# A change to a kernel

A Trainium2 kernel in raw Bass. Each change is traced through the code before it is run; then its result is given, and at the end why.

## The inputs

From the reference program:

~~~python
kernel_name = 'mk_macaron_d2_jaxref_r8_2c658b'
~~~

The reference program's inputs, by name, type and shape:

~~~text
L0_attn_x: float32 [8, 512, 128]
L0_attn_ln_gamma: float32 [128]
L0_attn_ln_beta: float32 [128]
L0_attn_in_proj_w: float32 [128, 512]
L0_attn_conv_w: float32 [256, 4]
L0_attn_conv_b: float32 [256]
L0_attn_x_proj_w: float32 [256, 40]
L0_attn_dt_proj_w: float32 [8, 256]
L0_attn_dt_proj_b: float32 [256]
L0_attn_A_log: float32 [256, 16]
L0_attn_D: float32 [256]
L0_attn_out_proj_w: float32 [256, 128]
L0_attn_glu_w: float32 [128, 256]
L0_attn_glu_b: float32 [256]
L0_ffn_W_gate: float32 [128, 8]
L0_ffn_W1: float32 [8, 128, 512]
L0_ffn_b1: float32 [8, 512]
L0_ffn_W2: float32 [8, 512, 128]
L0_ffn_b2: float32 [8, 128]
L1_attn_Wqkv: float32 [384, 128]
L1_attn_bqkv: float32 [384]
L1_attn_Wout: float32 [128, 128]
L1_attn_bout: float32 [128]
L1_ffn_w1s: float32 [128, 512]
L1_ffn_w2s: float32 [128, 512]
L1_ffn_w3s: float32 [512, 128]
L1_ffn_W1: float32 [8, 128, 512]
L1_ffn_W2: float32 [8, 128, 512]
L1_ffn_W3: float32 [8, 512, 128]
L1_ffn_Wg: float32 [128, 8]
~~~

## The kernel

This version passes the check below. Parts that the changes do not touch are left out, as marked.

~~~python
from contextlib import ExitStack
import numpy as np
import concourse.bass as bass
from concourse import mybir
F32 = mybir.dt.float32
F32R = mybir.dt.float32r
ALU = mybir.AluOpType
ACT = mybir.ActivationFunctionType
AX = mybir.AxisListType
NSEQ, SEQ, D = 8, 512, 128
P = 128
NT = SEQ // P
EPS = 1e-5
E = 8
HID = 512
HC = HID // P
# ... lines 17 to 26 left out
class Sems:
    def __init__(self, nc, ctx):
        self.nc, self.ctx = nc, ctx
        self.sem = {e: ctx.enter_context(nc.semaphore("done_" + e)) for e in ENGINES}
        self.at = {e: HEADROOM for e in ENGINES}
        self.started = False
    def dma(self, name, start):
        self.sem[name] = self.ctx.enter_context(self.nc.semaphore("dma_" + name))
        self.at[name] = start
class Steps:
    def __init__(self):
        self.steps = []
    def add(self, engine, name, emit, after=()):
        self.steps.append((engine, name, emit, after.split() if isinstance(after, str) else list(after), False))
    def dma(self, name, emit, after="", engine="sp"):
        self.steps.append((engine, name, emit, after.split(), True))
def run(nc, sems, before=None, loop=None, count=0, after=None):
    parts = [(p, n) for p, n in ((before, 1), (loop, count), (after, 1)) if p is not None]
    place, new, at = {}, [], dict(sems.at)
    per_part = []
    for part, n in parts:
        per, base = {}, {}
        looped = part is loop
        for engine, name, _, _, is_dma in part.steps:
            assert name not in place, name
            if is_dma:
                if name not in sems.sem:
                    sems.dma(name, 0 if engine == "pool" else HEADROOM)
                    at[name] = sems.at[name]
# ... lines 56 to 67 left out
    new_engines, sems.started = not sems.started, True
    def emit_all(part, n, per, engine, eng, i):
        waited = {}
        for who, name, emit, after_, is_dma in part.steps:
            if who != engine:
                continue
            for a in after_:
                what, _, lag = a.partition("@")
                s, k, looped, base = place[what]
# ... lines 77 to 85 left out
                eng.wait_ge(sems.sem[s], i * per[s] + value if inside else value)
            emit(eng, i).then_inc(sems.sem[name if is_dma else engine], 16 if is_dma else 1)
    def stream(engine):
        def body(eng):
            if new_engines:
                eng.sem_inc(sems.sem[engine], HEADROOM)
            if engine == "sp":
                for n in new:
                    eng.sem_inc(sems.sem[n], HEADROOM)
# ... lines 95 to 100 left out
            if engine == "sp":
                for part, _ in parts:
                    for s in part.steps:
                        if s[4]:
                            eng.wait_ge(sems.sem[s[1]], at[s[1]])
# ... lines 106 to 112 left out
    sems.at.update(at)
# ... lines 114 to 133 left out
def layernorm(st, n, src, dst, T, after, write_after=""):
# ... lines 135 to 154 left out
    return dict(stats=sb("stats", [P, NT, 6]), mv=sb("mv", [P, NT, 2]), sd=sb("sd", [P, NT]), rs=sb("rs", [P, NT]), tick=sb("tick", [P, 1]))
def transposes(out, src, ident, n=NT):
# ... lines 157 to 161 left out
def split_load(st, name, dram, raw, hi, lo, free=""):
# ... lines 163 to 165 left out
def three(eng, out, ahi, alo, bhi, blo, start, stop, skip=False):
    eng.matmul(out, ahi, bhi, start=start, stop=False, skip_group_check=skip)
    eng.matmul(out, ahi, blo, start=False, stop=False, skip_group_check=skip)
    return eng.matmul(out, alo, bhi, start=False, stop=stop, skip_group_check=skip)
def ffn(nc, sems, C, bank, xin, xout, w, gated):
    NE = E + 1 if gated else E
    NU = 2 if gated else 1
    with ExitStack() as ctx:
        def sb(name, shape, dt=F32):
            return ctx.enter_context(nc.sbuf_tensor(name + w["tag"], shape, dt))
        T = ln_tiles(sb)
        T["eps"] = C["eps"]
        up_hi = [sb(f"up_hi{u}", [P, NE, HID], F32R) for u in range(NU)]
        up_lo = [sb(f"up_lo{u}", [P, NE, HID], F32R) for u in range(NU)]
# ... lines 180 to 197 left out
        NR = 2
        gel = [sb(f"gel{r}", [P, SEQ]) for r in range(NR)] if gated else None
        hf = [sb(f"hf{r}", [P, SEQ]) for r in range(NR)]
        h_hi = [sb(f"h_hi{r}", [P, SEQ], F32R) for r in range(NR)]
        h_lo = [sb(f"h_lo{r}", [P, SEQ], F32R) for r in range(NR)]
        HB = bank[0:4]
        YB = bank[4:6]
        TB, GB = bank[6], bank[7]
        st = Steps()
# ... lines 207 to 271 left out
        pre = Steps()
        prep(pre, 0, 0, 0)
        pre.steps = [(a, b, c, d + ((["wg.lo"] + ([] if gated else ["b1"])) if b == "p0.gate" else []), f) for a, b, c, d, f in pre.steps]
        st.steps += pre.steps
        run(nc, sems, before=st)
        loop = Steps()
        for q in range(2):
# ... lines 279 to 304 left out
            def up(j, q=q):
                e, c = jobs[j]
                def emit(eng, i):
                    for u in range(NU):
                        s = slice(c * P, (c + 1) * P)
                        x = three(eng, HB[(j % nb) * NU + u][:], up_hi[u][:, e, s], up_lo[u][:, e, s], xT_hi[q][:], xT_lo[q][:], True, True)
                    return x
                name = f"h{q}.last" if j == len(jobs) - 1 else f"h{q}.{j}"
                main.add("pe", name, emit, px + " " + rd(j, nb))
                r = j % NR
                hn = name
                if gated:
                    main.add("act", f"g{q}.{j}", lambda eng, i: eng.activation(gel[r][:], HB[(j % nb) * NU][:], ACT.Gelu), hn + " " + nm("f", j, NR))
                    main.add("dve", f"f{q}.{j}", lambda eng, i: eng.tensor_tensor(hf[r][:], gel[r][:], HB[(j % nb) * NU + 1][:], ALU.mult), f"g{q}.{j} " + nm("l", j, NR))
                    main.add("act", f"i{q}.{j}", lambda eng, i: eng.copy(h_hi[r][:], hf[r][:]), f"f{q}.{j} " + nm("y", j, NR))
                else:
                    b = b1[:, e, c:c + 1]
                    main.add("act", f"f{q}.{j}", lambda eng, i: eng.activation(hf[r][:], HB[j % nb][:], ACT.Relu, bias=b), hn + " " + nm("l", j, NR))
                    main.add("act", f"i{q}.{j}", lambda eng, i: eng.activation(h_hi[r][:], HB[j % nb][:], ACT.Relu, bias=b), nm("y", j, NR))
                main.add("dve", f"l{q}.{j}", lambda eng, i: eng.tensor_tensor(h_lo[r][:], hf[r][:], h_hi[r][:].bitcast(F32), ALU.subtract), f"i{q}.{j} f{q}.{j} " + nm("y", j, NR))
            def rd(j, nb):
                return nm("f" if gated else "i", j, nb)
            def down(j, q=q):
                e, c = jobs[j]
                r = j % NR
                Y = YB[e % 2]
                def emit(eng, i):
                    for k in range(NT):
                        t = slice(k * P, (k + 1) * P)
                        x = three(eng, Y[:, t], h_hi[r][:, t], h_lo[r][:, t], dn_hi[:, e, c, :], dn_lo[:, e, c, :],
                                  c == 0 and k == 0, c == HC - 1 and k == NT - 1, skip=True)
                    return x
                free = ""
                if c == 0:
                    ee = e - 2
                    if ee >= 0:
                        free = f"a{q}.{ee}"
                    else:
                        ee = NE + ee
                        if NE % 2:
                            ee = NE - 1 if e % 2 == 0 else NE - 2
                        free = (f"acc{1 - q}.last" if ee == NE - 1 else f"a{1 - q}.{ee}") + ("@1" if q == 0 else "")
                main.add("pe", f"y{q}.{j}", emit, f"l{q}.{j} i{q}.{j} " + free)
                if c == HC - 1:
                    def accum(eng, i):
                        for k in range(NT):
                            x = eng.scalar_tensor_tensor(acc[q][:, k, :], Y[:, k * P:(k + 1) * P], mk[q][:, k, e:e + 1], acc[q][:, k, :], ALU.mult, ALU.add)
                        return x
                    prev = (f"acc{q}.x" + ("" if gated else f" b{q}.acc")) if e == 0 else f"a{q}.{e - 1}"
                    main.add("dve", f"acc{q}.last" if e == NE - 1 else f"a{q}.{e}", accum, f"y{q}.{j} {pn} " + prev)
            LEAD = 2
# ... lines 356 to 367 left out
        run(nc, sems, loop=loop, count=NSEQ // 2)
def consts(nc, sems, sb):
    C = dict(ident=sb("ident", [P, P]), eps=sb("eps", [P, 1]), one=sb("one", [P, 1]), pow2=sb("pow2", [P, E]))
    st = Steps()
    st.add("pool", "c.id0", lambda eng, i: eng.memset(C["ident"][:], 0.0))
    st.add("pool", "c.id", lambda eng, i: eng.affine_select(out=C["ident"][:], in_=C["ident"][:], compare_op=ALU.not_equal, fill=1.0,
                                                          base=0, pattern=[[-1, P]], channel_multiplier=1), "c.id0")
# ... lines 375 to 381 left out
    run(nc, sems, before=st)
    return C
def ffn0_weights(a):
    return dict(tag="_f0", up=[lambda e: a["L0_ffn_W1"][e]], down=lambda e: a["L0_ffn_W2"][e].rearrange("(c p) d -> p c d", p=P),
                gate=a["L0_ffn_W_gate"], b1=a["L0_ffn_b1"].rearrange("e (c p) -> (e c) p", p=P), b2=a["L0_ffn_b2"])
def ffn1_weights(a):
    def pick(shared, routed):
        return lambda e: a[routed][e] if e < E else a[shared]
    return dict(tag="_f1", up=[pick("L1_ffn_w1s", "L1_ffn_W1"), pick("L1_ffn_w2s", "L1_ffn_W2")],
                down=lambda e: pick("L1_ffn_w3s", "L1_ffn_W3")(e).rearrange("(c p) d -> p c d", p=P), gate=a["L1_ffn_Wg"])
def mamba(nc, sems, C, bank, xin, xout, a):
    with ExitStack() as ctx:
        def sb(name, shape, dt=F32):
            return ctx.enter_context(nc.sbuf_tensor(name + "_m", shape, dt))
        def two(name, shape, dt=F32):
            return [sb(name + str(p), shape, dt) for p in range(2)]
        T = ln_tiles(sb)
# ... lines 399 to 420 left out
        hT = sb("hT", [P, SEQ])
# ... lines 422 to 442 left out
        st = Steps()
        row = lambda ap: ap.rearrange("(h p) -> h p", p=P)
# ... lines 445 to 454 left out
        for k, (w, at, o0) in enumerate([(w_b, 0, RANK), (w_b, 32, RANK), (w_c, 0, RANK + NST), (w_c, 32, RANK + NST)]):
# ... lines 456 to 465 left out
        for k, off in enumerate((0, 32)):
            st.add("pool", f"z5{k}", lambda eng, i, off=off: eng.affine_select(
                out=sel_f[:], in_=sel_f[:], compare_op=ALU.not_equal, fill=1.0, base=-off, pattern=[[-1, NST], [0, P]],
                channel_multiplier=1), "z4" if k == 0 else "z50")
# ... lines 470 to 475 left out
                    x = eng.tensor_scalar(diag[:, h, k, :], C["ident"][:], conv_w[:, h, k:k + 1], None, ALU.mult)
            return x
        st.add("dve", "diag", taps, "mw7")
        def prep(st, par, ahead, q):
            n = f"p{q}"
            last = lambda name: "" if ahead == 0 else name
            back = "@1" if q == 1 else ""
# ... lines 483 to 492 left out
            for c in range(2 * NH):
                nm = f"{n}.in{c}"
                X = SX[(c + 1) % 2]
                before = f"{n}.h" if c < 2 else f"{n}.e{c - 2}"
                st.add("pe", nm, lambda eng, i, X=X, c=c: eng.matmul(X[:], w_in[:, c * P:(c + 1) * P], hT[:], start=True, stop=True),
                       before + f" {n}.h" + ("" if c else last(f" {prev}.v1{back}")))
                if c < NH:
                    st.add("act", f"{n}.e{c}", lambda eng, i, X=X, c=c: eng.copy(xi[:, c, TAPS - 1:], X[:]), nm + last(f" {prev}.conv{c}{back}"))
# ... lines 501 to 503 left out
            st.add("act", n + ".z1", lambda eng, i: eng.copy(T["actick"][:], C["eps"][:]), f"{n}.in3")
            for h in range(NH):
                X = SX[(h + 1) % 2]
# ... lines 507 to 520 left out
            st.add("act", n + ".dtr.s", lambda eng, i: eng.copy(dtr[:], SX[0][0:RANK, :]), n + ".dtr " + last(f"{prev}.dt1{back}"))
            for k, (w, dst) in enumerate(((w_b, bp), (w_c, cp))):
                X = SX[(k + 1) % 2]
                st.add("pe", f"{n}.bc{k}", proj(X, w, 64), f"{n}.u0 {n}.u1" + (f" {n}.dtr.s" if k else ""))
                st.add("act", f"{n}.sph{k}", lambda eng, i, X=X, dst=dst: eng.copy(dst[q][:], X[0:64, :]), f"{n}.bc{k} " + free)
                st.add("dve", f"{n}.spl{k}", lambda eng, i, X=X, dst=dst: eng.tensor_tensor(dst[q][32:64, :], X[32:64, :], dst[q][32:64, :].bitcast(F32), ALU.subtract),
                       f"{n}.sph{k}")
            for h in range(NH):
                X = SX[(h + 1) % 2]
# ... lines 530 to 532 left out
                vold = f" {n}.sp{h - 1}" if h else last(f" {prev}.sp1{back}")
# ... lines 534 to 538 left out
                st.add("dve", f"{n}.du{h}", lambda eng, i, h=h: eng.tensor_tensor(du[q][:, h, :], dt[q][:, h, :], u[q][:, h, :], ALU.mult), f"{n}.sp{h}")
        T["actick"] = sb("actick", [P, 1])
        pre = Steps()
        prep(pre, 0, 0, 0)
        needs = {"p0.h": ["cols"], "p0.in0": ["mw0"], "p0.u0": ["cols"], "p0.e0": ["z3"], "p0.conv0": ["diag"], "p0.dtr": ["mw1"],
                 "p0.bc0": ["mx0", "mx1", "mx2", "mx3"], "p0.dt0": ["mw2"], "p0.T": ["cols"], "p0.v0": ["cols"]}
        st.steps += [(e, nm, f, list(af) + needs.get(nm, []), d) for e, nm, f, af, d in pre.steps]
        run(nc, sems, before=st)
        loop = Steps()
        for q in range(2):
            main, side = Steps(), Steps()
# ... lines 550 to 552 left out
            def nm(kind, j, dj, total):
                k = j - dj
                return f"{kind}{q}.{k}" if k >= 0 else f"{kind}{1 - q}.{k + total}" + ("@1" if q == 0 else "")
# ... lines 556 to 560 left out
            def ysum(j, q=q):
                n, h = jobs[j]
                y_free = "" if n else (f"yd{1 - q}.{h}" + ("@1" if q == 0 else ""))
                main.add("pe", f"ys{q}.{j}", lambda eng, i: eng.matmul(SY[h][:], C["ident"][:], ph[j % 3][:], start=n == 0, stop=n == NST - 1,
                                                                    skip_group_check=True),
                         f"ph{q}.{j} " + y_free)
            for j, (n, h) in enumerate(jobs):
# ... lines 568 to 575 left out
                main.add("dve", f"db{q}.{j}", (lambda n, h, j, q: lambda eng, i: eng.tensor_tensor(db[j % 2][:], du[q][:, h, :], SB[n % 2][:], ALU.mult))(n, h, j, q),
                         f"bc{q}.{n}")
                main.add("dve", f"hs{q}.{j}", (lambda j: lambda eng, i: eng.tensor_tensor_scan(hs[j % 2][:], da[j % RA][:], db[j % 2][:], 0.0, ALU.mult, ALU.add))(j),
                         f"da{q}.{j} db{q}.{j}")
                main.add("dve", f"ph{q}.{j}", (lambda n, j: lambda eng, i: eng.tensor_tensor(ph[j % 3][:], hs[j % 2][:], SC[n % 2][:], ALU.mult))(n, j),
                         f"hs{q}.{j} " + nm("ys", j, 3, NJ))
# ... lines 582 to 585 left out
            for h in range(NH):
                main.add("dve", f"yd{q}.{h}", (lambda h, q: lambda eng, i: eng.scalar_tensor_tensor(y2[h][:], u[q][:, h, :], cols[:, DV + h:DV + h + 1], SY[h][:], ALU.mult, ALU.add))(h, q),
                         f"ys{q}.{NJ - NH + h} op{1 - q}{other}")
                main.add("dve", f"y2{q}.{h}", (lambda h, q: lambda eng, i: eng.tensor_tensor(y2[h][:], y2[h][:], sz[q][:, h, :], ALU.mult))(h, q), f"yd{q}.{h}")
# ... lines 590 to 594 left out
            main.add("act", f"gT{q}", lambda eng, i: eng.activation(gT[:], SB[0][:], ACT.Gelu), f"op{q} gl{1 - q}{other}")
# ... lines 596 to 602 left out
            for k2 in range(2):
# ... lines 604 to 606 left out
                main.add("dve", f"go{q}.{k2}", (lambda G, k2, q: lambda eng, i: eng.tensor_tensor(o[q][:, 2 * k2:2 * k2 + 2, :], G[:, :, 0:D], sg[:, 2 * k2:2 * k2 + 2, :], ALU.mult))(G, k2, q),
# ... lines 608 to 612 left out
            head = Steps()
            head.steps = main.steps[4:cut]
            loop.steps += main.steps[:4] + merge(head, side).steps + main.steps[cut:]
        fix = {"bc0.0": ["fin1@1", "gT1@1"], "bc1.0": ["fin0", "gT0"], "bc0.1": ["fin1@1"], "bc1.1": ["fin0"]}
        loop.steps = [(e, nm, f, list(af) + fix.get(nm, []), d) for e, nm, f, af, d in loop.steps]
        run(nc, sems, loop=loop, count=NSEQ // 2)
def attention(nc, sems, C, bank, xin, xout, a):
    NB = SEQ // QB
    KP = SEQ + 2 * PAD
    BB = 4
    HB = NB // 2
    VW = HG * HD + 1
    with ExitStack() as ctx:
        def sb(name, shape, dt=F32):
            return ctx.enter_context(nc.sbuf_tensor(name + "_a", shape, dt))
        T = ln_tiles(sb)
        T["eps"] = C["eps"]
# ... lines 630 to 639 left out
        two = lambda name, shape: [sb(name + str(p), shape) for p in range(2)]
        qd = [[sb(f"qd{p}{g}", [P, NB, HG, QB]) for g in range(HG)] for p in range(2)]
        kT = [[sb(f"kT{p}{g}", [P, KP]) for g in range(HG)] for p in range(2)]
        vb = two("vb", [KW, NB, HG, VW])
        s = two("s", [P, NB, KW])
        mx = two("mx", [P, NB])
        pT = [sb(f"pT{r}", [KW, BB, P]) for r in range(3)]
        rc = two("rc", [P, HB])
        o1 = two("o1", [P, HB, HG * HD])
        oT = sb("oT", [P, SEQ])
        o = two("o", [P, NT, D])
        BS, BT, BO, BZ, BX = bank[0:2], bank[2:4], bank[4], bank[5], bank[6:8]
        st = Steps()
# ... lines 653 to 665 left out
        st.add("pe", "bT", lambda eng, i: eng.transpose(BX[0][:, 0:2 * HG], b_rows[:], C["ident"][0:2 * HG, 0:2 * HG]), "mv0 mv1")
# ... lines 667 to 673 left out
        def quadrants(name, emit, after):
            for r in range(HG):
                last = r == HG - 1
                st.add("pool", name if last else f"{name}.{r}", lambda eng, i, r=r: emit(eng, r, slice(32 * r, 32 * r + 32)), after if r == 0 else f"{name}.{r - 1}")
        quadrants("m3", lambda eng, r, p: eng.affine_select(out=band[p, :], in_=band[p, :], compare_op=ALU.is_ge, fill=-1e30, base=0,
                                                          pattern=[[1, KW]], channel_multiplier=-1), "m2")
        quadrants("m4", lambda eng, r, p: eng.affine_select(out=band[p, :], in_=band[p, :], compare_op=ALU.is_ge, fill=-1e30, base=WIN - 1,
                                                          pattern=[[-1, KW]], channel_multiplier=1), "m3")
        quadrants("m5", lambda eng, r, p: eng.memset(own[p, HD * r:HD * r + HD], 1.0), "m4")
        quadrants("m6", lambda eng, r, p: eng.affine_select(out=fold[p, :], in_=fold[p, :], compare_op=ALU.not_equal, fill=1.0, base=0,
                                                          pattern=[[-1, QB]], channel_multiplier=1), "m5")
# ... lines 685 to 700 left out
        def prep(st, par, ahead, q):
            n = f"p{q}"
            last = lambda name: "" if ahead == 0 else name
            back = "@1" if q == 1 else ""
            prev = f"p{1 - q}"
            free = last(f"s.last{q}" + back)
            vfree = last(f"ot{q}.{HG - 1}.1" + back)
            st.dma(n + ".x", lambda eng, i: eng.dma_start(xp[:], tokens(xin, group_of(i, par, ahead))), last(f"{prev}.ln.out{back}"))
            layernorm(st, n + ".ln", xp, xn, T, n + ".x", last(f"{prev}.T{back}"))
            st.add("pe", n + ".T", transposes(BX[0], xn, C["ident"]), n + ".ln.out " + last(f"{prev}.v2{back}"))
            st.add("act", n + ".xT", lambda eng, i: eng.copy(xT[:, PAD:PAD + SEQ], BX[0][:]), n + ".T " + last(f"{prev}.vm3{back}"))
            units = [(w, g) for g in range(HG) for w in (0, 1)]
            readers = [n + ".xT", last(f"{prev}.v3{back}")]
            for k, (w, g) in enumerate(units):
                X = BX[k % 2]
                W = (w_q, w_k)[w]
                st.add("pe", f"{n}.m{k}", lambda eng, i, X=X, W=W, g=g: eng.matmul(X[:], W[:, g, :], xT[:, PAD:PAD + SEQ], start=True, stop=True),
                       f"{n}.xT {readers[k % 2]}")
                bias = b_cols[:, w * HG + g:w * HG + g + 1]
                if w == 0:
                    def evac(eng, i, X=X, g=g):
                        for r in range(HG):
                            p = slice(32 * r, 32 * r + 32)
# ... lines 724 to 730 left out
            for k in range(NB // 4):
                X = BX[k % 2]
                def vals(eng, i, X=X, k=k):
                    for j in range(4):
                        b = 4 * k + j
                        keys = slice(b * QB, b * QB + KW)
# ... lines 737 to 740 left out
                st.add("act", f"{n}.v{k}", lambda eng, i, X=X, k=k: eng.copy(vb[q][:, 4 * k:4 * k + 4, :, 0:VW - 1], X[0:KW, :].rearrange("p (b g c) -> p b g c", b=4, g=HG)),
                       f"{n}.vm{k} " + vfree)
                readers[k % 2] = f"{n}.v{k}"
        pre = Steps()
        prep(pre, 0, 0, 0)
        needs = {"p0.m0": ["mx0", "mx1", "m8"], "p0.e0": ["b_cols", "mq"], "p0.e1": ["b_cols", "m9"], "p0.vm0": ["mw0", "mw2", "v1", "m8"], "p0.v0": ["m9"]}
        st.steps += [(e, nm, f, list(af) + needs.get(nm, []), d) for e, nm, f, af, d in pre.steps]
        run(nc, sems, before=st)
        loop = Steps()
        scale = float(1.0 / np.sqrt(np.float32(HD)))
        for q in range(2):
            main, side = Steps(), Steps()
            w1 = "" if q else "@1"
            ready = f"p{q}.e6{w1} p{q}.e7{w1}"
            main.dma(f"ox{q}", (lambda q: lambda eng, i: eng.dma_start(o[q][:], tokens(xin, group_of(i, q))))(q), f"st{q}@1")
            def before(g, kind):
                return f"{kind.format(q=q, g=g - 1)}" if g else f"{kind.format(q=1 - q, g=HG - 1)}{w1}"
            def before2(g, kind):
                return kind.format(q=q, g=g - 2) if g >= 2 else kind.format(q=1 - q, g=HG + g - 2) + w1
            def scores(g, q=q):
                S, M = s[g % 2], mx[g % 2]
                for c in range(NB // BB):
                    X = BS[c % 2]
# ... lines 764 to 768 left out
                    prev = f"sm{q}.{g}.{c - 2}" if c >= 2 else before(g, "sm{q}.{g}." + str(c + 2))
                    name = f"s.last{q}" if (g, c) == (HG - 1, NB // BB - 1) else f"sc{q}.{g}.{c}"
                    main.add("pe", name, mm, f"{ready} {prev}")
                    main.add("dve", f"sm{q}.{g}.{c}", lambda eng, i, X=X, c=c: eng.scalar_tensor_tensor(
                        S[:, c * BB:(c + 1) * BB, :], X[:, 0:BB * KW].rearrange("p (b k) -> p b k", k=KW), scale, band[:, None, :].to_broadcast([P, BB, KW]), ALU.mult, ALU.add),
                        name + " " + before2(g, "pt{q}.{g}.3"))
                main.add("dve", f"mx{q}.{g}", lambda eng, i: eng.reduce_max(M[:], S[:], AX.X), f"sm{q}.{g}.3")
                main.add("dve", f"sb{q}.{g}", lambda eng, i: eng.tensor_tensor(S[:], S[:], M[:, :, None].to_broadcast([P, NB, KW]), ALU.subtract), f"mx{q}.{g}")
                main.add("act", f"ex{q}.{g}", lambda eng, i: eng.activation(S[:], S[:], ACT.Exp), f"sb{q}.{g}")
            def outputs(g, q=q):
                S = s[g % 2]
                for c in range(NB // BB):
                    k = g * (NB // BB) + c
                    X, W = BT[c % 2], pT[k % 3]
                    def tr(eng, i, X=X, c=c):
                        for j in range(BB):
                            x = eng.transpose(X[0:KW, j * P:(j + 1) * P], S[:, c * BB + j, :], C["ident"][:])
                        return x
                    prev = f"pe{q}.{g}.{c - 2}" if c >= 2 else before(g, "pe{q}.{g}." + str(c + 2))
                    main.add("pe", f"pt{q}.{g}.{c}", tr, f"ex{q}.{g} {prev} op{1 - q}.r{w1}")
                    kk = k - 3
                    old = f"pv{q}.{kk // 4}.{kk % 4}" if kk >= 0 else f"pv{1 - q}.{(kk + 16) // 4}.{(kk + 16) % 4}{w1}"
                    main.add("act", f"pe{q}.{g}.{c}", lambda eng, i, X=X, W=W: eng.copy(W[:].rearrange("p b q -> p (b q)"), X[0:KW, :]), f"pt{q}.{g}.{c} {old}")
                    h = c // 2
                    def pv(eng, i, W=W, c=c):
                        for j in range(BB):
                            b = c * BB + j
                            at = (b % HB) * VW
                            x = eng.matmul(BO[:, at:at + VW], W[:, j, :], vb[q][:, b, g, :], start=True, stop=True)
                        return x
                    bo = (f"on{q}.{g}.0" if h else before(g, "on{q}.{g}.1"))
                    main.add("pe", f"pv{q}.{g}.{c}", pv, f"pe{q}.{g}.{c} {bo}")
                    if c % 2:
                        O = BO[:, 0:HB * VW].rearrange("p (b c) -> p b c", c=VW)
                        R, Z = rc[h], o1[h]
                        zold = before(g, "ot{q}.{g}." + str(h))
                        main.add("dve", f"rc{q}.{g}.{h}", lambda eng, i, O=O, R=R: eng.reciprocal(R[:], O[:, :, VW - 1]), f"pv{q}.{g}.{c}")
                        main.add("dve", f"on{q}.{g}.{h}", lambda eng, i, O=O, R=R, Z=Z: eng.tensor_tensor(Z[:], O[:, :, 0:VW - 1], R[:, :, None].to_broadcast([P, HB, HG * HD]), ALU.mult),
                                 f"rc{q}.{g}.{h} {zold}")
                        main.add("dve", f"om{q}.{g}.{h}", lambda eng, i, Z=Z: eng.tensor_tensor(Z[:], Z[:], own[:, None, :].to_broadcast([P, HB, HG * HD]), ALU.mult),
                                 f"on{q}.{g}.{h}")
                        def ot(eng, i, Z=Z, h=h):
                            for j in range(HB):
                                b = h * HB + j
                                x = eng.matmul(BZ[32 * g:32 * g + 32, b * QB:(b + 1) * QB], Z[:, j, :], fold[:], start=True, stop=True)
                            return x
                        main.add("pe", f"ot{q}.{g}.{h}", ot, f"om{q}.{g}.{h} oc{1 - q}{w1}")
            scores(0)
            for g in range(HG):
                if g + 1 < HG:
                    scores(g + 1)
                outputs(g)
            main.add("act", f"oc{q}", lambda eng, i: eng.copy(oT[:], BZ[:]), f"ot{q}.{HG - 1}.1 op{1 - q}{w1}")
            def proj(eng, i):
                for k in range(NT):
                    t = slice(k * P, (k + 1) * P)
                    eng.matmul(BT[0][:, t], oT[:, t], w_o[:], start=True, stop=False)
                    x = eng.matmul(BT[0][:, t], ones[:], b_o[:], start=False, stop=True)
                return x
            main.add("pe", f"op{q}", proj, f"oc{q} pe{q}.{HG - 1}.2")
            main.add("dve", f"op{q}.r", (lambda q: lambda eng, i: eng.tensor_tensor(o[q][:], o[q][:], BT[0][:].rearrange("p (k d) -> p k d", d=D), ALU.add))(q), f"op{q} ox{q}")
            main.dma(f"st{q}", (lambda q: lambda eng, i: eng.dma_start(tokens(xout, group_of(i, q)), o[q][:]))(q), f"op{q}.r")
            prep(side, q, 1, 1 - q)
# ... lines 832 to 851 stand in the diff
        U32, I32 = mybir.dt.uint32, mybir.dt.int32
        two = lambda name, shape, dt=F32: [sb(name + str(p), shape, dt) for p in range(2)]
        T = ln_tiles(sb)
        T["eps"] = C["eps"]
        up_hi = [sb(f"up_hi{u}", [P, E + 1, HID], F32R) for u in range(NU)]
        up_lo = [sb(f"up_lo{u}", [P, E + 1, HID], F32R) for u in range(NU)]
        dn = sb("dn", [P, E + 1, HC, D])
        wg = sb("wg", [P, E])
        raw = [sb(f"raw{r}", [P, HID]) for r in range(3)]
        xp, xn, xT = two("xp", [P, NT, D]), two("xn", [P, NT, D]), sb("xT", [P, SEQ])
        xn_all = sb("xn_all", [P, TILES, D])
        lg = sb("lg", [P, TILES, E])
        mx, ge, wt, v1 = sb("mx", [P, TILES]), sb("ge", [P, TILES, E]), sb("wt", [P, TILES, E]), sb("v1", [P, TILES])
        oh, ohr = sb("oh", [P, TILES, E]), sb("ohr", [P, TILES * E], F32R)
        tri, one_r = sb("tri", [P, P], F32R), sb("one_r", [P, P], F32R)
        tri_f, one_f = sb("tri_f", [P, P]), sb("one_f", [P, E * TILES])
# ... lines 868 to 879 stand in the diff
        st.dma("wg", lambda eng, i: eng.dma_start(wg[:], w["gate"]))
        last, n = ["", "", ""], 0
        for u in range(NU):
            for e in range(E + 1):
                r = n % 3
                hi, lo = up_hi[u][:, e, :], up_lo[u][:, e, :]
                st.dma(f"w{n}", (lambda r, u, e: lambda eng, i: eng.dma_start(raw[r][:], w["up"][u](e)))(r, u, e), last[r], engine="pool" if False else "act_q" if False else "sp")
                st.add("pool", f"w{n}.hi", (lambda r, hi: lambda eng, i: eng.tensor_copy(hi, raw[r][:]))(r, hi), f"w{n}")
                st.add("pool", f"w{n}.lo", (lambda r, hi, lo: lambda eng, i: eng.tensor_tensor(lo, raw[r][:], hi.bitcast(F32), ALU.subtract))(r, hi, lo), f"w{n}.hi")
                last[r] = f"w{n}.lo"
                n += 1
        weights = st
        st = Steps()
        st.dma("wg", lambda eng, i: eng.dma_start(wg[:], w["gate"]))
        for q in range(2):
            w1 = "" if q else "@1"
            loop.dma(f"x{q}", (lambda q: lambda eng, i: eng.dma_start(xp[q][:], tokens(xin, group_of(i, q))))(q), f"ln{q}.out@1")
            layernorm(loop, f"ln{q}", xp[q], xn[q], T, f"x{q}", f"T{q}@1 xs{q}@1 keep{q}@1")
            loop.dma(f"xs{q}", (lambda q: lambda eng, i: eng.dma_start(tokens(xs[XS_SHARED * P:, :], group_of(i, q)), xn[q][:]))(q), f"ln{q}.out")
            loop.add("act", f"keep{q}", (lambda q: lambda eng, i: eng.copy(xn_all[:, bass.ds((i * 2 + q) * NT, NT), :], xn[q][:]))(q), f"ln{q}.out")
            loop.add("pe", f"T{q}", transposes(HB[q], xn[q], C["ident"]), f"ln{q}.out xc{q}@1")
            loop.add("act", f"xc{q}", (lambda q: lambda eng, i: eng.copy(xT[:], HB[q][:]))(q), f"T{q} gt{1 - q}{w1}")
            def gate(eng, i, q=q):
                for k in range(NT):
                    x = eng.matmul(HT[q][:, k * E:(k + 1) * E], xT[:, k * P:(k + 1) * P], wg[:], start=True, stop=True)
                return x
            loop.add("pe", f"gt{q}", gate, f"xc{q} lg{q}@1 wg")
            loop.add("dve", f"lg{q}", (lambda q: lambda eng, i: eng.tensor_copy(lg[:, bass.ds((i * 2 + q) * NT, NT), :], HT[q][:, 0:NT * E].rearrange("p (k e) -> p k e", e=E)))(q), f"gt{q}")
        rt = Steps()
        every = lambda ap, n: ap[:, :, None].to_broadcast([P, TILES, n])
        pow2 = C["pow2"][:, None, :].to_broadcast([P, TILES, E])
        chain = [""]
        def dve(name, emit, extra=""):
            rt.add("dve", name, emit, f"{chain[0]} {extra}")
            chain[0] = name
        tt = lambda out, a, b, op: (lambda eng, i: eng.tensor_tensor(out, a, b, op))
        dve("r.max", lambda eng, i: eng.reduce_max(mx[:], lg[:], AX.X), "lg0 lg1")
        dve("r.ge", tt(ge[:], lg[:], every(mx, E), ALU.is_ge))
        dve("r.wt", tt(wt[:], ge[:], pow2, ALU.mult))
        dve("r.v1", lambda eng, i: eng.reduce_sum(v1[:], wt[:], AX.X))
        dve("r.st", tt(wt[:], every(v1, E), pow2, ALU.is_ge))
        dve("r.o0", lambda eng, i: eng.tensor_copy(oh[:, :, 0:1], wt[:, :, 0:1]))
        dve("r.oh", tt(oh[:, :, 1:E], wt[:, :, 1:E], wt[:, :, 0:E - 1], ALU.subtract))
        dve("r.ohr", lambda eng, i: eng.tensor_copy(ohr[:], oh[:].rearrange("p t e -> p (t e)")))
        rt.add("pe", "r.rank", lambda eng, i: eng.matmul(XB[:, 0:TILES * E], tri[:], ohr[:], start=True, stop=True), "r.ohr t.tri")
        rt.add("pe", "r.tot", lambda eng, i: eng.matmul(YB[:, 0:TILES * E], one_r[:], ohr[:], start=True, stop=True), "r.ohr t.one")
        dve("r.t", lambda eng, i: eng.tensor_copy(tot[:], YB[:, 0:TILES * E].rearrange("p (t e) -> p e t", e=E)), "r.tot")
        flat = lambda t: t[:].rearrange("p e t -> p (e t)")
        dve("r.cum", lambda eng, i: eng.tensor_tensor_scan(flat(cum), one_f[:], flat(tot), 0.0, ALU.mult, ALU.add), "t.onef")
        dve("r.exc", tt(exc[:], cum[:], tot[:], ALU.subtract))
        dve("r.cnt", tt(cnt[:], cum[:, :, TILES - 1], exc[:, :, 0], ALU.subtract))
        dve("r.many", tt(many[:], cnt[:, :, None].to_broadcast([P, E, TILES]), steps128[:, None, :].to_broadcast([P, E, TILES]), ALU.is_gt), "t.s128")
        dve("r.ntl", lambda eng, i: eng.reduce_sum(ntl[:], many[:], AX.X))
        dve("r.tc", lambda eng, i: eng.tensor_tensor_scan(tcum[:], one_f[:, 0:E], ntl[:], 0.0, ALU.mult, ALU.add))
        dve("r.b0", tt(base[:], tcum[:], ntl[:], ALU.subtract))
        dve("r.b1", lambda eng, i: eng.tensor_scalar(base[:], base[:], float(P), float(XS_ROUTED * P), ALU.mult, ALU.add))
        dve("r.b2", tt(base[:], base[:], exc[:, :, 0], ALU.subtract))
        dve("r.pos", tt(exc[:], exc[:], base[:, :, None].to_broadcast([P, E, TILES]), ALU.add))
        dve("r.row", tt(wt[:], XB[:, 0:TILES * E].rearrange("p (t e) -> p t e", e=E), exc[:].rearrange("p e t -> p t e"), ALU.add), "r.rank")
# ... lines 939 to 945 stand in the diff
        tb.add("pool", "t.0", lambda eng, i: eng.memset(tri_f[:], 1.0))
        tb.add("pool", "t.1", lambda eng, i: eng.affine_select(out=tri_f[:], in_=tri_f[:], compare_op=ALU.is_gt, fill=0.0, base=0, pattern=[[1, P]], channel_multiplier=-1), "t.0")
        tb.add("pool", "t.tri", lambda eng, i: eng.tensor_copy(tri[:], tri_f[:]), "t.1")
# ... lines 949 to 955 stand in the diff
        for c in range(E + 1):
# ... lines 957 to 1020 stand in the diff
        acc, sh = xp, xn
        for g in range(NSEQ):
            q = g % 2
            for k in range(NT):
                t = g * NT + k
                fin.dma(f"sc{t}", (lambda t: lambda eng, i: eng.indirect_dma_start(
                    xn_all[:, t, :], None, ys[:, :], bass.IndirectOffsetOnAxis(slot[:, t:t + 1], 0)))(t), engine="pool")
            old = f"fo{g - 2}" if g >= 2 else ""
            fin.dma(f"fx{g}", (lambda g, q: lambda eng, i: eng.dma_start(acc[q][:], tokens(xin, g)))(g, q), old)
            fin.dma(f"fs{g}", (lambda g, q: lambda eng, i: eng.dma_start(sh[q][:], tokens(ys[XS_SHARED * P:, :], g)))(g, q), f"fb{g - 2}" if g >= 2 else "")
            fin.add("dve", f"fa{g}", (lambda g, q: lambda eng, i: eng.scalar_tensor_tensor(acc[q][:], sh[q][:], 0.5, acc[q][:], ALU.mult, ALU.add))(g, q), f"fx{g} fs{g}")
            rows = xn_all[:, g * NT:(g + 1) * NT, :]
            fin.add("dve", f"fb{g}", (lambda rows, q: lambda eng, i: eng.scalar_tensor_tensor(acc[q][:], rows, 0.5, acc[q][:], ALU.mult, ALU.add))(rows, q),
                    f"fa{g} " + " ".join(f"sc{g * NT + k}" for k in range(NT)))
            fin.dma(f"fo{g}", (lambda g, q: lambda eng, i: eng.dma_start(tokens(xout, g), acc[q][:]))(g, q), f"fb{g}")
        run(nc, sems, before=fin)
NAMES = ["L0_attn_x", "L0_attn_ln_gamma", "L0_attn_ln_beta", "L0_attn_in_proj_w", "L0_attn_conv_w", "L0_attn_conv_b",
         "L0_attn_x_proj_w", "L0_attn_dt_proj_w", "L0_attn_dt_proj_b", "L0_attn_A_log", "L0_attn_D", "L0_attn_out_proj_w",
# ... lines 1039 to 1042 left out
def program(nc, a, out):
    with ExitStack() as ctx:
        sems = Sems(nc, ctx)
        C = consts(nc, sems, lambda name, shape, dt=F32: ctx.enter_context(nc.sbuf_tensor(name, shape, dt)))
        bank = [ctx.enter_context(nc.psum_tensor(f"bank{b}", [P, SEQ], F32)) for b in range(8)]
        x = [a["L0_attn_x"]] + [nc.dram_tensor(f"x{k}", [NSEQ * SEQ, D], F32, kind="Internal").ap() for k in range(1, 6)] + [out]
        xs = nc.dram_tensor("xs", [XS_TILES * P, D], F32, kind="Internal").ap()
        ys = nc.dram_tensor("ys", [XS_TILES * P, D], F32, kind="Internal").ap()
        clear_rows(nc, sems, xs)
        f0, f1 = ffn0_weights(a), ffn1_weights(a)
        ffn(nc, sems, C, bank, x[0], x[1], f0, gated=False)
        mamba(nc, sems, C, bank, x[1], x[2], a)
        ffn(nc, sems, C, bank, x[2], x[3], f0 | {"tag": "_f0b"}, gated=False)
        ffn1(nc, sems, C, bank, x[3], x[4], f1, xs, ys)
        attention(nc, sems, C, bank, x[4], x[5], a)
        ffn1(nc, sems, C, bank, x[5], x[6], f1 | {"tag": "_f1b"}, xs, ys)
def kernel(**inputs):
# ... lines 1060 to 1063 left out
    for name in NAMES:
        v = np.asarray(inputs[name])
        if name == "L0_attn_x":
            v = v.reshape(NSEQ * SEQ, D)
        if name in TRANSPOSED:
            v = v.T
        v = np.ascontiguousarray(v)
        arrays["in_" + name] = v
        a[name] = nc.dram_tensor("in_" + name, v.shape, mybir.dt.from_np(v.dtype), kind="ExternalInput").ap()
    out = nc.dram_tensor("out_0", [NSEQ * SEQ, D], F32, kind="ExternalOutput").ap()
    program(nc, a, out)
    r = run_bass_kernel_spmd(nc, [arrays], core_ids=[0])
    return r.results[0]["out_0"].reshape(NSEQ, SEQ, D)
~~~

## The check

Each version is built for the chip and then run in the instruction-level simulator with its race detector on. The run must end, and the outputs must be finite and agree with the reference within bounds. A version can fail by a data race, a semaphore race, a deadlock, NaN or inf, wrong values, a read of memory that it has not written, or a refusal by the build. The simulator fills memory that was never written with NaN and refuses most reads of bytes that still belong to an earlier tile.

## Change 1, to the kernel above

~~~diff
--- before.py
+++ after.py
@@ -832,20 +832,21 @@
             loop.steps += merge(main, side).steps
         run(nc, sems, loop=loop, count=NSEQ // 2)
 RT = NSEQ * NT + E
-XS_SHARED, XS_ROUTED = 1, NSEQ * NT + 2
-XS_TILES = XS_ROUTED + RT + 1
+XS_SHARED, XS_ROUTED = 2, NSEQ * NT + 4
+XS_TILES = XS_ROUTED + RT
 TILES = NSEQ * NT
+CLEAR = 4
 def clear_rows(nc, sems, xs):
     with ExitStack() as ctx:
-        zero = ctx.enter_context(nc.sbuf_tensor("zero", [P, 5, D], F32))
+        zero = ctx.enter_context(nc.sbuf_tensor("zero", [P, CLEAR, D], F32))
         st = Steps()
         st.add("pool", "c.zero", lambda eng, i: eng.memset(zero[:], 0.0))
-        for k in range(XS_TILES // 5):
-            st.dma(f"w{k}", (lambda k: lambda eng, i: eng.dma_start(xs[k * 5 * P:(k + 1) * 5 * P, :].rearrange("(k p) d -> p k d", p=P), zero[:]))(k), "c.zero")
-        assert XS_TILES % 5 == 0
+        for k in range(XS_TILES // CLEAR):
+            st.dma(f"w{k}", (lambda k: lambda eng, i: eng.dma_start(xs[k * CLEAR * P:(k + 1) * CLEAR * P, :].rearrange("(k p) d -> p k d", p=P), zero[:]))(k), "c.zero")
+        assert XS_TILES % CLEAR == 0
         run(nc, sems, before=st)
 def ffn1(nc, sems, C, bank, xin, xout, w, xs, ys):
-    NU = 2
+    NU, U = 2, 4
     with ExitStack() as ctx:
         def sb(name, shape, dt=F32):
             return ctx.enter_context(nc.sbuf_tensor(name + w["tag"], shape, dt))
@@ -868,12 +869,14 @@
         tot, cum, exc = sb("tot", [P, E, TILES]), sb("cum", [P, E, TILES]), sb("exc", [P, E, TILES])
         cnt, ntl, tcum, base = sb("cnt", [P, E]), sb("ntl", [P, E]), sb("tcum", [P, E]), sb("base", [P, E])
         steps128 = sb("steps128", [P, TILES])
-        tile_no = sb("tile_no", [1, RT + 4])
+        tile_no = sb("tile_no", [1, RT])
         many = sb("many", [P, E, TILES])
         slot_f, slot = sb("slot_f", [P, TILES]), sb("slot", [P, TILES], U32)
-        te_f, te_c, te = sb("te_f", [1, RT + 4]), sb("te_c", [1, RT + 4, E - 1]), sb("te", [1, RT + 4], I32)
-        xg = two("xg", [P, D])
-        x_hi, x_lo = two("x_hi", [P, P], F32R), two("x_lo", [P, P], F32R)
+        te_f, te_c, te = sb("te_f", [1, RT]), sb("te_c", [1, RT, E - 1]), sb("te", [1, RT], I32)
+        four = lambda name, shape, dt=F32: [sb(name + str(p), shape, dt) for p in range(U)]
+        xg = four("xg", [P, D])
+        x_hi, x_lo = four("x_hi", [P, P], F32R), four("x_lo", [P, P], F32R)
+        te_tab = sb("te_tab", [1, RT // U + 1, 2 * U], I32)
         gel, hf, hT, yb = two("gel", [P, HID]), two("hf", [P, HID]), two("hT", [P, HID]), two("yb", [P, D])
         HB, HT, XB, YB = bank[0:4], bank[4:6], bank[6], bank[7]
         st, loop = Steps(), Steps()
@@ -939,7 +942,7 @@
         dve("r.own", tt(wt[:], wt[:], oh[:], ALU.mult))
         dve("r.sum", lambda eng, i: eng.reduce_sum(slot_f[:], wt[:], AX.X))
         dve("r.slot", lambda eng, i: eng.tensor_copy(slot[:], slot_f[:]))
-        dve("r.te", tt(te_c[:], tile_no[:, :, None].to_broadcast([1, RT + 4, E - 1]), tcum[0:1, None, 0:E - 1].to_broadcast([1, RT + 4, E - 1]), ALU.is_ge), "t.no")
+        dve("r.te", tt(te_c[:], tile_no[:, :, None].to_broadcast([1, RT, E - 1]), tcum[0:1, None, 0:E - 1].to_broadcast([1, RT, E - 1]), ALU.is_ge), "t.no")
         dve("r.tf", lambda eng, i: eng.reduce_sum(te_f[:], te_c[:], AX.X))
         dve("r.ti", lambda eng, i: eng.tensor_copy(te[:], te_f[:]))
         tb = Steps()
@@ -949,7 +952,7 @@
         tb.add("pool", "t.onef", lambda eng, i: eng.memset(one_f[:], 1.0))
         tb.add("pool", "t.one", lambda eng, i: eng.tensor_copy(one_r[:], one_f[:, 0:P]), "t.onef")
         tb.add("pool", "t.s128", lambda eng, i: eng.iota(steps128[:], [[P, TILES]], base=0, channel_multiplier=0, allow_small_or_imprecise_dtypes=True), "t.one")
-        tb.add("pool", "t.no", lambda eng, i: eng.iota(tile_no[:], [[1, RT + 4]], base=0, channel_multiplier=0, allow_small_or_imprecise_dtypes=True), "t.s128")
+        tb.add("pool", "t.no", lambda eng, i: eng.iota(tile_no[:], [[1, RT]], base=0, channel_multiplier=0, allow_small_or_imprecise_dtypes=True), "t.s128")
         tb.steps += st.steps
         wl = Steps()
         wl.steps = [s for s in weights.steps if s[1] != "wg"]
@@ -957,64 +960,95 @@
             wl.dma(f"wd{c}", (lambda c: lambda eng, i: eng.dma_start(dn[:, c, :, :], w["down"](c)))(c))
         wl.steps += rt.steps
         run(nc, sems, before=tb, loop=loop, count=NSEQ // 2, after=wl)
+        LEAD = dict(ld=-4, T=-2, xh=-2, xl=-2, up=0, g=0, f=0, ht=1, hc=1, dn=2, yc=2, st=2)
         def tile_loop(region, tiles, expert, alongside):
-            pre, loop = Steps(), Steps()
-            row = lambda t: bass.ds(t * P, P) if not isinstance(t, int) else slice(t * P, t * P + P)
-            for t in range(2):
-                pre.dma(f"x.{t}", (lambda t: lambda eng, i: eng.dma_start(xg[t][:], xs[row(region + t), :]))(t))
-            pre.add("pe", "T.", lambda eng, i: eng.transpose(XB[:, 0:P], xg[0][:], C["ident"][:]), "x.0")
-            pre.add("act", "xh.", lambda eng, i: eng.copy(x_hi[0][:], XB[:, 0:P]), "T.")
-            pre.add("dve", "xl.", lambda eng, i: eng.tensor_tensor(x_lo[0][:], XB[:, 0:P], x_hi[0][:].bitcast(F32), ALU.subtract), "xh.")
-            pre.add("dve", "f.", lambda eng, i: eng.memset(hf[1][:], 0.0))
-            for q in range(2):
-                o = 1 - q
-                w1 = "" if q else "@1"
-                j = lambda i, d: i * 2 + (q + d)
-                def load(eng, i, q=q):
-                    return eng.dma_start(xg[q][:], xs[bass.ds(((i * 2 + (q + 2)) % tiles) * P + region * P, P), :])
-                loop.dma(f"ld{q}", load, f"T{o}{w1} T.")
-                def up(eng, i, q=q):
+            pre, loop, post = Steps(), Steps(), Steps()
+            regs = {}
+            def ref(h, *wanted):
+                out = []
+                for kind, d in wanted:
+                    back = -((h + d + LEAD[kind]) // U)
+                    assert back >= 0
+                    out.append(f"{kind}{(h + d) % U}" + (f"@{back}" if back else ""))
+                return " ".join(out)
+            def turn_in(part, name, t, after):
+                part.add("pe", f"{name}T{t}", lambda eng, i: eng.transpose(XB[:, 0:P], xg[t][:], C["ident"][:]), after[0])
+                part.add("act", f"{name}xh{t}", lambda eng, i: eng.copy(x_hi[t][:], XB[:, 0:P]), f"{name}T{t} " + after[1])
+                part.add("dve", f"{name}xl{t}", lambda eng, i: eng.tensor_tensor(x_lo[t][:], XB[:, 0:P], x_hi[t][:].bitcast(F32), ALU.subtract), f"{name}xh{t}")
+            def turn_hidden(part, name, h, after):
+                t, r = (h - 1) % U, (h - 1) % 2
+                def ht(eng, i):
+                    for c in range(HC):
+                        x = eng.transpose(HT[r][:, c * P:(c + 1) * P], hf[r][:, c * P:(c + 1) * P], C["ident"][:])
+                    return x
+                part.add("pe", f"{name}ht{t}", ht, after[0])
+                part.add("act", f"{name}hc{t}", lambda eng, i: eng.copy(hT[r][:], HT[r][:]), f"{name}ht{t} " + after[1])
+            def down(part, name, h, row, after):
+                t, r = (h - 2) % U, h % 2
+                def dn_(eng, i):
                     if expert is None:
-                        r = eng.value_load(te[0:1, bass.ds(i * 2 + q, 1)], min_val=0, max_val=E - 1)
-                        W = lambda t: t[:, bass.ds(r, 1), :].rearrange("p a n -> p (a n)")
+                        x0 = regs["down"][h]
+                        W = lambda c: dn[:, bass.ds(x0, 1), c, :].rearrange("p a n -> p (a n)")
+                    else:
+                        W = lambda c: dn[:, expert, c, :]
+                    for c in range(HC):
+                        x = eng.matmul(YB[:, 0:D], hT[r][:, c * P:(c + 1) * P], W(c), start=c == 0, stop=c == HC - 1)
+                    return x
+                part.add("pe", f"{name}dn{t}", dn_, after[0])
+                part.add("dve", f"{name}yc{t}", lambda eng, i: eng.tensor_copy(yb[r][:], YB[:, 0:D]), f"{name}dn{t} " + after[1])
+                part.dma(f"{name}st{t}", lambda eng, i: eng.dma_start(ys[row(i), :], yb[r][:]), f"{name}yc{t}")
+            def experts(eng, at, lo, n):
+                if expert is None:
+                    _, r = nc.values_load_multi_w_load_instructions(te_tab[0:1, at, lo:lo + n], engines=(mybir.EngineType.PE,), min_val=0, max_val=E - 1)
+                    return list(r)
+            for t in range(U):
+                pre.dma(f"p.ld{t}", (lambda t: lambda eng, i: eng.dma_start(xg[t][:], xs[(region + t) * P:(region + t + 1) * P, :]))(t))
+            turn_in(pre, "p.", 0, ("p.ld0", ""))
+            turn_in(pre, "p.", 1, ("p.ld1 p.xl0", ""))
+            pre.add("dve", "p.f", lambda eng, i: eng.memset(hf[1][:], 0.0))
+            pre.add("dve", "p.h", lambda eng, i: eng.memset(hT[0][:], 0.0))
+            for h in range(U):
+                r = h % 2
+                def up(eng, i, h=h, r=r):
+                    if expert is None:
+                        if h == 0:
+                            x = experts(eng, i, 0, 2 * U)
+                            regs.update(up=x[:U], down=x[U:])
+                        e = regs["up"][h]
+                        W = lambda t: t[:, bass.ds(e, 1), :].rearrange("p a n -> p (a n)")
                     else:
                         W = lambda t: t[:, expert, :]
                     for u in range(NU):
-                        x = three(eng, HB[2 * q + u][:], x_hi[q][:], x_lo[q][:], W(up_hi[u]), W(up_lo[u]), True, True)
+                        x = three(eng, HB[2 * r + u][:], x_hi[h][:], x_lo[h][:], W(up_hi[u]), W(up_lo[u]), True, True)
                     return x
-                loop.add("pe", f"up{q}", up, f"xl{o}{w1} xl. f{q}@1")
-                loop.add("act", f"g{q}", (lambda q: lambda eng, i: eng.activation(gel[q][:], HB[2 * q][:], ACT.Gelu))(q), f"up{q} f{q}@1")
-                loop.add("dve", f"f{q}", (lambda q: lambda eng, i: eng.tensor_tensor(hf[q][:], gel[q][:], HB[2 * q + 1][:], ALU.mult))(q), f"g{q} ht{o}{w1}")
-                def ht(eng, i, o=o):
-                    for c in range(HC):
-                        x = eng.transpose(HT[o][:, c * P:(c + 1) * P], hf[o][:, c * P:(c + 1) * P], C["ident"][:])
-                    return x
-                loop.add("pe", f"ht{q}", ht, f"f{o}{w1} f. hc{q}@1")
-                loop.add("act", f"hc{q}", (lambda o: lambda eng, i: eng.copy(hT[o][:], HT[o][:]))(o), f"ht{q} dn{q}@1")
-                loop.add("pe", f"T{q}", (lambda o: lambda eng, i: eng.transpose(XB[:, 0:P], xg[o][:], C["ident"][:]))(o), f"ld{o}{w1} x.1 xl{o}{w1}")
-                loop.add("act", f"xh{q}", (lambda o: lambda eng, i: eng.copy(x_hi[o][:], XB[:, 0:P]))(o), f"T{q} up{o}{w1}")
-                loop.add("dve", f"xl{q}", (lambda o: lambda eng, i: eng.tensor_tensor(x_lo[o][:], XB[:, 0:P], x_hi[o][:].bitcast(F32), ALU.subtract))(o), f"xh{q}")
-                def down(eng, i, q=q, o=o):
-                    if expert is None:
-                        r = eng.value_load(te_prev[0:1, bass.ds(i * 2 + q, 1)], min_val=0, max_val=E - 1)
-                        W = lambda c: dn[:, bass.ds(r, 1), c, :].rearrange("p a n -> p (a n)")
-                    else:
-                        W = lambda c: dn[:, expert, c, :]
-                    for c in range(HC):
-                        x = eng.matmul(YB[:, 0:D], hT[o][:, c * P:(c + 1) * P], W(c), start=c == 0, stop=c == HC - 1)
-                    return x
-                loop.add("pe", f"dn{q}", down, f"hc{q} yc{o}{w1}")
-                loop.add("dve", f"yc{q}", (lambda o: lambda eng, i: eng.tensor_copy(yb[o][:], YB[:, 0:D]))(o), f"dn{q} st{q}@1")
-                loop.dma(f"st{q}", (lambda q, o: lambda eng, i: eng.dma_start(ys[bass.ds(i * 2 * P + (q - 1 + region) * P, P), :], yb[o][:]))(q, o), f"yc{q}")
+                loop.add("pe", f"up{h}", up, "p.xl1 " + ref(h, ("xl", 0), ("f", -2)))
+                loop.add("act", f"g{h}", (lambda r: lambda eng, i: eng.activation(gel[r][:], HB[2 * r][:], ACT.Gelu))(r), ref(h, ("up", 0), ("f", -2)))
+                loop.add("dve", f"f{h}", (lambda r: lambda eng, i: eng.tensor_tensor(hf[r][:], gel[r][:], HB[2 * r + 1][:], ALU.mult))(r), ref(h, ("g", 0), ("ht", -2)))
+                turn_in(loop, "", (h + 2) % U, (ref(h, ("ld", 2), ("xl", 1)) + f" p.ld{(h + 2) % U} p.xl1", ref(h, ("up", -2))))
+                loop.dma(f"ld{h}", (lambda h: lambda eng, i: eng.dma_start(xg[h][:], xs[bass.ds(((i * U + (h + 4)) % tiles) * P + region * P, P), :]))(h),
+                         ref(h, ("T", 0)) + " p.T1")
+                turn_hidden(loop, "", h, (ref(h, ("f", -1), ("hc", -3)) + " p.f", ref(h, ("dn", -3))))
+                down(loop, "", h, (lambda h: lambda i: bass.ds(i * U * P + (h - 2 + region) * P, P))(h), (ref(h, ("hc", -2), ("yc", -3)) + " p.h", ref(h, ("st", -4))))
+            end = lambda k: slice((region + tiles - k) * P, (region + tiles - k + 1) * P)
+            turn_hidden(post, "e.", U, ("f3 hc1", "dn1"))
+            def last_experts(eng, i):
+                if expert is None:
+                    regs["down"] = dict(zip((U, U + 1), experts(eng, slice(RT // U, RT // U + 1), U, 2)))
+                return eng.transpose(XB[:, 0:P], xg[0][:], C["ident"][:])
+            post.add("pe", "e.regs", last_experts, "xl3 ld0")
+            down(post, "e.", U, lambda i: end(2), ("hc2 yc1", "st0"))
+            down(post, "e.", U + 1, lambda i: end(1), ("e.hc3 e.yc2", "st1"))
             pre.steps += alongside.steps
-            run(nc, sems, before=pre, loop=loop, count=tiles // 2 + 1)
-        te_prev = sb("te_prev", [1, RT + 4], I32)
+            run(nc, sems, before=pre, loop=loop, count=tiles // U, after=post)
         sc = Steps()
         for t in range(TILES):
             sc.dma(f"sc{t % 8}.{t}" if False else f"sc{t}", (lambda t: lambda eng, i: eng.indirect_dma_start(
                 xs[:, :], bass.IndirectOffsetOnAxis(slot[:, t:t + 1], 0), xn_all[:, t, :], None))(t), engine="pool")
-        sc.add("dve", "te.0", lambda eng, i: eng.memset(te_prev[:, 0:1], 0))
-        sc.add("dve", "te.1", lambda eng, i: eng.tensor_copy(te_prev[:, 1:RT + 4], te[:, 0:RT + 3]), "te.0")
+        by_slot = te[:].rearrange("o (n u) -> o n u", u=U)
+        sc.add("dve", "te.0", lambda eng, i: eng.memset(te_tab[:], 0))
+        sc.add("dve", "te.1", lambda eng, i: eng.tensor_copy(te_tab[:, 0:RT // U, 0:U], by_slot), "te.0")
+        sc.add("dve", "te.2", lambda eng, i: eng.tensor_copy(te_tab[:, 0:RT // U, U + 2:2 * U], by_slot[:, :, 0:2]), "te.1")
+        sc.add("dve", "te.3", lambda eng, i: eng.tensor_copy(te_tab[:, 1:RT // U + 1, U:U + 2], by_slot[:, :, 2:4]), "te.2")
         tile_loop(XS_SHARED, TILES, E, sc)
         tile_loop(XS_ROUTED, RT, None, Steps())
         fin = Steps()
~~~

### Trace

1. Hunks in order.
 - Layout: XS_SHARED 1→2, XS_ROUTED 34→36, XS_TILES becomes 36+40=76. `zero` is [P,4,D], and clear_rows issues 76/4=19 DMAs.
 - SBUF: tile_no, te_f, te_c, te shrink from 44 to 40 columns. xg, x_hi, x_lo go from two to four buffers. te_tab [1,11,8] I32 is new.
 - r.te and t.no follow the 40 columns.
 - tile_loop: four slots a trip, LEAD/ref for the waits, a `post` part, and expert registers loaded once a trip. It touches XB (bank 6), YB (bank 7), HB (banks 0-3), HT (banks 4-5), hf, hT, yb, and the ld/st/p.ld/e.st semaphores.
 - te_prev is replaced by te.0 to te.3, which fill te_tab.

2. Row ranges. Shared tiles are 2..33. `(h - 2 + region)` with i=0 stores two dummy tiles at 0 and 1; the last loop trip (i=7, h=3) stores 28+1+2=31; `end(2)` and `end(1)` store 32 and 33. Routed tiles are 36..75: dummies at 34 and 35, loop to 73, post 74 and 75. No two stores share a tile. 76 % 4 == 0 holds, so all of xs is cleared. tiles//U is 8 and 10, both exact.

3. Load indices. `ld{h}` loads tile (4i+h+4) % tiles into xg[h]. At i=7 (shared) it wraps to tiles 0..3, in bounds. xg growth is 1 KiB per partition, the hi/lo pairs 2 KiB, te_tab 352 bytes, while te_prev and the 44-wide tiles give some back. Growth is small, so no sum is formed.

4. Is the expert table right? te_tab row n, columns 0..3, holds te[4n..4n+3]. Columns 6,7 hold te[4n], te[4n+1], for down slots 2 and 3 (tiles 4n, 4n+1). Columns 4,5 of row n+1 hold te[4n+2], te[4n+3], the tiles finished in slots 0 and 1 of the next trip. Row 0 columns 4,5 are 0 from `memset(te_tab[:], 0)`, serving the dummies. Row 10 columns 4,5 hold tiles 38 and 39 for `post`. te.0 to te.3 are chained and sit in the shared loop's run, one run before the reads. Values agree. Whether the multi-load helper accepts these slices and the register count cannot be read from the diff.

5. ref meaning. Tile h+d of a kind is issued at slot h+d+LEAD; the trip lag is minus its floor over 4. Up at h=0: `xl0@1` (slot 2 of the previous trip) and `f2@1`; on trip 0, `p.xl1` covers p.xl0, since p.T1 waits for it. Middle trip, h=2: up2 waits xl2 (slot 0) and f0 (slot 0), guarding x_hi[2] and HB[0:2]. These are the right accesses.

6. Hidden path. At slot 0 trip 0, ht reads hf[1], filled by p.f, and waits on it. dn at slot 0 reads hT[0], filled by p.h. At slot 1, dn reads hT[1], written by hc3 at slot 0, and waits for hc3. f{h} waits ht of tile h-2 (slot h-1) before rewriting hf[r]. hc waits dn of tile h-3, the last reader of that hT. yc waits st of tile h-4, the last reader of that yb. dn waits yc of tile h-3 for YB. All close.

7. Input path in the loop. T at slot h writes XB after `("xl", 1)`, that is, the xl issued at slot h-1, the last XB reader. xh waits up of tile h-2 before rewriting the same x_hi. xl follows xh, so x_lo is covered as well. `ld{h}` waits T of tile h, the reader of xg[h]; T of the next tile waits that ld, so each ld semaphore has one DMA in flight. Loop order is sound.

8. The tail: which input step goes last? Slot h turns t=(h+2)%4, so slots 0,1,2,3 issue xl2, xl3, xl0, xl1. The last reads of XB in the loop are xh1 (ACT) and xl1 (DVE) in slot 3.
 The post step is `post.add("pe", "e.regs", last_experts, "xl3 ld0")`, and its emit transposes into `XB[:, 0:P]`. xl3 is slot 1's step, two slots too early. Following the loop's pattern for a slot 4 gives xl of tile 5, which is xl1. Does another wait order xl1 before e.regs?

9. PE order at the end: up3, T1, ht2, dn1, e.ht3, e.regs. DVE order in slot 3: f3, xl1, yc1. ACT order: g3, xh1, hc2.
 - ht2 waits f2 and hc0: slots 2 and 1.
 - dn1 waits hc1 and yc0, both slot 2; yc0 precedes f3 and xl1 on DVE.
 - e.ht3 waits f3, hc1, p.f. f3 is the DVE step immediately before xl1; hc1 precedes g3 and xh1 on ACT.
 - e.regs waits xl3 and ld0. ld0 is issued at slot 0 and waits T0 of the previous trip.
 The first PE wait that covers xh1 is `hc2` and the first that covers xl1 is `yc1`, both on e.dn2, which is issued after e.regs.

10. So in the last trip (i=7 shared, i=9 routed) PE may write bank 6, columns 0..127, while xl1 or xh1 reads the same bytes. T1's completion does not help: it starts those reads. Between f3's completion and e.regs lie only e.ht3's transposes in the shared loop, and waits (hc1, ld0) that cover neither xh1 nor xl1. The Trainium skill's PSUM page says TensorE writing a bank × quadrant against a VectorE or ScalarE read must be semaphore-guarded, since the hardware does not arbitrate.
 The data is discarded at the end (xl1 feeds a wrapped tile that is never used), so values need not change; the unordered access remains. The wait's exact value is formed in omitted lines of `run`; the named step is xl3, whose last-trip position is before xl1.

11. Remaining places. e.ht3 writes HT[1]: hc1 read it last, correct. hc writes hT[1] after dn1, correct. e.dn2 after hc2 and yc1, e.dn3 after e.hc3 and e.yc2, yb after st0 and st1: all the right last users. New DMA semaphore names are roughly ten more; the full total cannot be formed. No cycle shows: each same-trip wait points to an earlier slot or an earlier step of the slot.

12. Weighing: layout, table and steady loop trace clean. The one fault is the post transpose into XB, guarded by xl3 where xl1 is the last reader, in both tile loops of ffn1. It is unordered on every schedule, first met in the shared loop. A build objection to the register loads is only a possibility. The forecast is that the race detector reports the XB access.

Verdict before the run: it fails with a data race (chance of passing: 10 in 100).

### Result

The version failed with a data race.

~~~text
PsumBankConflict: PSUM bank conflict (core 0): PE WRITE(bank6) and the earlier Activation READ(bank6) both use PSUM bank 6, partitions 0-31, and nothing orders them: the earlier instruction is Activation instruction #1710 and engine PE is only synchronized with Activation instructions through #1709.
Prior Instruction I-9646 : ACT TensorCopy wait:S[done_pe]>=R[Activation_tmp_9643] out=[dt.float32r@x_hi1_f1_set:[[128, 128], [1, 128]]] in=[dt.float32@bank6_set:[[512, 128], [1, 128]]]  update:S[done_act]++1
Current Instruction I-9888 :  PE Matmult wait:S[dma_ld0]>=16512 out=[dt.float32@bank6_set:[[512, 128], [1, 128]]] in=[dt.float32@ident_set:[[128, 128], [1, 128]], dt.float32@xg0_f1_set:[[128, 128], [1, 128]]] start_tensor_calc=True stop_tensor_calc=True is_transpose=True tile_size=(128, 128) tile_position=(0, 0)  update:S[done_pe]++1
~~~

## Trying a fix

Steps 8 to 10 found this fault: instruction I-9888 is the transpose of `e.regs` into bank6, and I-9646, Activation #1710 writing `x_hi1`, is the last trip's `xh1`. PE is covered only through #1709. The wait must name `xl1`, which itself waits for `xh1`.

~~~diff
--- before.py
+++ after.py
@@ -1036,5 +1036,5 @@
                     regs["down"] = dict(zip((U, U + 1), experts(eng, slice(RT // U, RT // U + 1), U, 2)))
                 return eng.transpose(XB[:, 0:P], xg[0][:], C["ident"][:])
-            post.add("pe", "e.regs", last_experts, "xl3 ld0")
+            post.add("pe", "e.regs", last_experts, "xl1 ld0")
             down(post, "e.", U, lambda i: end(2), ("hc2 yc1", "st0"))
             down(post, "e.", U + 1, lambda i: end(1), ("e.hc3 e.yc2", "st1"))
~~~

`xl1` is the last reader of XB on DVE and follows `xh1` on ACT, so one wait covers both, as in the loop's own transposes. Both calls of `tile_loop` share the line. The wait points to an earlier part, so no cycle and no new storage arise. The remaining risk is the routed loop, whose register loads and table the stopped run had not yet reached; the other tail waits name the right last users. Chance of passing: 88 in 100.

The patched version passed the check.

The run confirms the cure: the patched version passes the check, the routed loop included; it was not run on a chip. The patch ends the overlap of `e.regs` with `xh1` and `xl1`; in the routed loop the register loads of that step, which do not touch XB, wait too. "must name `xl1`" is too strong: `hc2 yc1` would order both reads too. "had not yet reached" is wrong for the filling of the table: `te.0` to `te.3` stand in the `pre` part of the shared call, ahead of its loop.

## Why change 1 failed

A TensorE write to PSUM must be ordered after the last access by each other engine to the bank and quadrants that it writes. Before the change, each `T{q}` waited for the previous slot's `xl{o}` and `tile_loop` had no closing part. By the skill's PSUM page, such an overlap raises PSUM_COLLISION and completes with status 1004; a run on the chip could end so (not tried), although the wrapped tile's data is discarded.

The trace in hindsight. The trace's forecast was right. Step 8 decided it by finding that the last trip's final XB step is slot 3's, and step 9 by checking that no other PE wait covers it before e.regs. The message names the ACT reader, which steps 9 and 10 included beside xl1. Step 9 is false in "e.ht3 waits f3, hc1, p.f": its wait is `("f3 hc1", "dn1")`, with the PE part `f3 hc1` and no p.f; the finding is unaffected. The patched version's pass settles step 4's doubt about the register loads and step 11's about semaphore names.

To carry over. When an unrolled loop gains a closing part that reuses a PSUM bank, find the loop's last access to that bank on each other engine, whichever slot holds it, and check that the closing write is ordered after it, directly or through other waits, since buffer numbers rotate and the highest-numbered step need not be the last.
